# A change to a kernel

A Trainium2 kernel in raw Bass. Each change is traced through the code before it is run; then its result is given, and at the end why.

## The inputs

From the reference program:

~~~python
kernel_name = 'mk_decoder_postln_d1_seqx_r4_4fc5f6'
~~~

The reference program's inputs, by name, type and shape:

~~~text
x: float32 [2, 512, 1024]
ctx_4096: float32 [2, 1024, 1024]
L0_attn_wq: float32 [4096, 1024]
L0_attn_wk: float32 [1024, 1024]
L0_attn_wv: float32 [1024, 1024]
L0_attn_wo: float32 [1024, 4096]
L0_xattn_x1_scale: float32 [1]
L0_xattn_x1_zp: float32 [1]
L0_xattn_x2_scale: float32 [1]
L0_xattn_x2_zp: float32 [1]
L0_ffn_w_gate: float32 [2752, 1024]
L0_ffn_w_up: float32 [2752, 1024]
L0_ffn_w_down: float32 [1024, 2752]
~~~

## The kernel

This version passes the check below. Parts that the changes do not touch are left out, as marked.

~~~python
from contextlib import ExitStack
import concourse.bass as bass
from concourse import mybir
F32 = mybir.dt.float32
F32R = mybir.dt.float32r
BF16 = mybir.dt.bfloat16
U32 = mybir.dt.uint32
U8 = mybir.dt.uint8
I32 = mybir.dt.int32
ALU = mybir.AluOpType
ACT = mybir.ActivationFunctionType
AX_X = mybir.AxisListType.X
P = 128
BATCH, SEQ, DM = 2, 512, 1024
TOK = BATCH * SEQ
TILES = TOK // P
TPB = SEQ // P
DC = DM // P
HQ, HKV, HD = 32, 8, 128
GROUP = HQ // HKV
UNITS = GROUP * BATCH
KCTX = 1024
KC = KCTX // P
FFN = 2752
FC = -(-FFN // P)
REST = FFN - (FC - 1) * P
SAMPLE = 256
HALF = 512
NH = DM // HALF
SCALE = float(HD) ** -0.5
EPS = 1e-5
MASKED = -3.0e38
ROUND = 12582912.0
QMAX = 255.0
LOW_BY_POOL = 6
CENTRE = 128.0
PA11, PS2, PA12, PS3, PS1, PA22, PS4 = range(7)
PRODUCTS = (PA11, PS2, PA12, PS3, PS1, PA22, PS4)
FIRST_ORDER = (PA11, PS1, PA12, PS2, PS3, PA22, PS4)
OPENS = (PA11, PS2, PS1, PA22)
QUADS = (HQ + 2 * HKV) // 2
KH = DC // 2
SLOT_PRODUCTS = ((0, 1, 2), (3, 4, 5), (6, 7, 8), (9, 10, 11), (12,), (13,))
PLAIN_BLOCKS = (PA11, PS1, PA12, PA22)
HEADS_FROM = 2
UNITS_FROM = HQ // 2 + HEADS_FROM
EARLY_STEPS = (0, 3, 6), (2, 5), (1, 4), (0, 3, 6)
EARLY_GU, EARLY_D = 2, 8
EARLY = EARLY_GU + EARLY_D
U_TILES = 3 * FC
def wait(engine, semaphore, count):
    if not isinstance(count, int) or count > 0:
        engine.wait_ge(semaphore, count)
def build(nc, x_rows, x_cols, w_att, ctx_rows, x1_scale, x1_zp, x2_scale, x2_zp, w_gu, w_down, out):
    with ExitStack() as stack:
        def sem(name):
            return stack.enter_context(nc.semaphore(name))
# ... lines 58 to 177 left out
        ps = stack.enter_context(nc.psum_tensor("ps", [P, 8, HALF], F32))
        def bank(i):
            return ps[:, i, :]
# ... lines 181 to 185 left out
        def qt(ap):
            return ap.rearrange("p (a k) -> p a k", a=TPB)
# ... lines 188 to 278 left out
        u_step = sem("u_step")
        u_sized = sem("u_sized")
# ... lines 281 to 312 left out
        k_rows = nc.dram_tensor("k_rows", (HKV, BATCH, P, SEQ), F32).ap()
        v_rows = nc.dram_tensor("v_rows", (HKV, BATCH, P, SEQ), F32).ap()
        q_rows = nc.dram_tensor("q_rows", (HKV, GROUP, BATCH, P, SEQ), F32).ap()
        wo_high = nc.dram_tensor("wo_high", (HKV + 1, GROUP, P, DM), F32).ap()
        wo_low = nc.dram_tensor("wo_low", (HKV + 1, GROUP, P, DM), F32).ap()
        def plain(ap):
            return ap.bitcast(F32)
        def chunk(ap, c):
            return ap[:, c, :]
# ... lines 322 to 329 left out
        BLOCKS = (PA11, PA12, PS3, PS2, PS1, PA22, PS4)
        S_1, C_11 = 1, 2
        S_2, S_3, C_22, C_21, C_12 = range(1, 6)
        def product_count(n, i):
            return n * 7 + (1 + (FIRST_ORDER if isinstance(n, int) and n == 1 else PRODUCTS).index(i) + 1)
        def product_before(n, i):
            if isinstance(n, int) and n < 2:
                return {PA11: 3, PS1: 4, PA12: 7, PA22: 8}.get(i, 0) if n == 1 else 0
            return product_count(n - 1, i) if isinstance(n, int) else n * 7 + (PRODUCTS.index(i) - 5)
        def block_count(n, i):
            if isinstance(n, int) and n == 0:
                return PLAIN_BLOCKS.index(i) + 1
            order = FIRST_ORDER if isinstance(n, int) and n == 1 else BLOCKS
            return n * 7 + (order.index(i) - 2)
        def block_before(n, i):
            if isinstance(n, int):
                return block_count(n - 1, i) if n > 1 else 0
            return n * 7 + (BLOCKS.index(i) - 9)
        def sum_count(n, i):
            order = (PS1, PS3, PS2, PS4) if isinstance(n, int) and n == 1 else (PS3, PS2, PS1, PS4)
            return n * 4 + (order.index(i) - 3)
        def copy_count(n, k):
            return n * 2 + (k + 2)
        def corner_count(n, k):
            return n * 5 + (k - 5)
        X_ORDER = (X11, X12, X21, X22, PS1 + 10, PS2 + 10, PS3 + 10, PA22 + 10)
        def x_count(i, c):
            return X_ORDER.index(i) * KH + c + 1
        def x_operand(block):
            if block == X12:
                return b12_h, b12_l
            i = {X11: PA11, X21: PA12, X22: PS4}[block]
            return xo_h[i], xo_l[i]
        def operand_count(i, c):
            return x_count({PA11: X11, PA12: X21, PS4: X22}.get(i, i + 10), c)
        def x_arrived(engine, block, c):
            if block == X11:
                engine.wait_ge(x_part[block][c], 16)
            elif block == X12:
                engine.wait_ge(x_part[block][c // 2], 32)
            else:
                engine.wait_ge(x_part[block][0], 64)
        def last_product(i):
            return product_count(QUADS - 1, i)
        def x_raw(block, c):
            place_of = {X11: xf_l[PA22], X12: xf_l[PS3], X21: xf_h[PA22], X22: xf_h[PS2]}[block]
            return chunk(place_of, c)
        def a_block(odd, row, half):
            return raw[odd][:, row, half * HALF:(half + 1) * HALF]
        def weight_source(odd, i):
            if i in (PA11, PA12, PA22):
                return a_block(odd, int(i == PA22), int(i != PA11))
            return s2_sum[:, :] if i == PS2 else wf_l[i][:, :]
# ... lines 383 to 388 left out
        def unit(j):
            return j % 2, (j % UNITS) // GROUP, j % GROUP
# ... lines 391 to 396 left out
        def late_product(event):
            return QUADS - 2 + event // 7, PRODUCTS[event % 7]
        OUT_BLOCKS = HKV * 2 * TILES
        TILE_ADDED = [OUT_BLOCKS - 13, OUT_BLOCKS - 12] + [OUT_BLOCKS - 14 + 2 * t for t in range(2, TILES)]
        S1, Z1, S2, Z2, R1, R2, S12, NZ2S, NZ1S, KNZ2, SIZE_G, SIZE_U, SIZE_D, INV_G, INV_U, INV_D, SIZE_G128, SIZE_D128, TOP, TOP128, UNROUND = range(21)
        u_gu = nc.dram_tensor("u_gu", (FC + 10, 2, P, DM), F32).ap()
        u_dn = nc.dram_tensor("u_dn", (FC + 3, P, DM), BF16).ap()
        def is_down(s):
            return s >= EARLY_GU if s < EARLY else (s - EARLY) % UNITS >= 6
        def size_of(s):
            return 2 if is_down(s) else s % 2
# ... lines 408 to 414 left out
        def place_of(s):
            return s % 2 + (2 if s >= EARLY else 0)
        def unit_at(s):
            return f_down[place_of(s)] if is_down(s) else f_unit[place_of(s)]
        def early_tile(n, k):
            if n < UNITS_FROM or n >= UNITS_FROM + len(EARLY_STEPS) or k not in EARLY_STEPS[n - UNITS_FROM]:
                return None
            before = EARLY_STEPS[:n - UNITS_FROM]
            return sum(len(steps) for steps in before) + EARLY_STEPS[n - UNITS_FROM].index(k)
        def param(i):
            return prm[:, i:i + 1]
        CONSTS = 10
        DN_TURNS = (FC - 6) // 4
        assert FC % 4 == 2 and DN_TURNS == TPB
        PAIRS = FC // 2
        def unit_of(m, by_batch):
            return (m % 2, m // 2) if by_batch else (m // 2, m % 2)
        U_STEPS = 3
        U_BANK = [6, 4, 0, 2]
        def ctx_quantised(k):
            return ctx_q[:, k, :]
        def ln_of(k, t):
            return ln[:, k % 2 * 2 + t % 2, :]
        def choose(engine):
            engine.wait_ge(path_chosen, 1)
            return engine.value_load(general[0:1, 0:1], min_val=0, max_val=1)
        block = stack.enter_context(nc.Block())
        @block.sync
        def _(sp):
            def quad_source(n, row):
                if n < HKV:
                    return w_att[2 * n % HKV + row, n // (HKV // 2)]
                head = 2 * (n - HKV) + row
                return w_att[head // GROUP, 2 + head % GROUP]
            def quad_rows(n, row, b):
                if n < HKV:
                    return (k_rows, v_rows)[n // (HKV // 2)][2 * n % HKV + row, b]
                head = 2 * (n - HKV) + row
                return q_rows[head // GROUP, head % GROUP, b]
            def load_quad(n):
                if n > 1:
                    sp.wait_ge(w_low, block_count(n - 2, PA22 if n == 2 else PS4))
                for row in range(2):
                    sp.dma_start(raw[n % 2][:, row, :], quad_source(n, row)).then_inc(raw_loaded[n % 2], 16)
# ... lines 459 to 471 left out
            def wait_kept(quads):
                for kept in (c11_kept, c22_kept, c21_kept, c12_kept):
                    sp.wait_ge(kept, 16 * quads)
            def load_query(g, j):
                par, b, h = unit(j)
                wait(sp, q_low, g * UNITS + j)
                sp.dma_start(q_raw[:, :], q_rows[g if j < UNITS else g + 1, h, b]).then_inc(q_loaded, 16)
            def load_key(g, b):
                wait(sp, k_low, g * BATCH + b)
                sp.dma_start(k_raw[:, :], k_rows[g if b < BATCH else g + 1, b % BATCH]).then_inc(k_loaded, 16)
            def load_value(g, b):
                wait(sp, vt_done, g * BATCH + b)
                sp.dma_start(v_raw[:, :], v_rows[g if b < BATCH else g + 1, b % BATCH]).then_inc(v_loaded, 16)
# ... lines 485 to 492 left out
            def load_head(g, h, e, before):
                if before is not None:
                    sp.wait_ge(wp_low, before)
                sp.dma_start(wp_raw[e][:, :], w_att[g, 6 + h]).then_inc(wp_loaded[e], 16)
            def keep_head(g, h, e, count):
                sp.wait_ge(wp_low, count)
                sp.dma_start(wo_high[g + 1, h], plain(wp_h[e][:, :])).then_inc(wp_kept[e], 16)
                sp.dma_start(wo_low[g + 1, h], plain(wp_l[e][:, :])).then_inc(wp_kept[e], 16)
            def load_tile(g, s):
                sp.dma_start(f_raw[place_of(s)][:, :], tile_of(g, s, w_gu, w_down)).then_inc(fr_loaded[s % 2], 16)
# ... lines 503 to 512 left out
            def tiles_slot(g, j, first, last):
# ... lines 514 to 518 left out
                if j > 0:
                    keep_tile(g, EARLY + j - 1)
                elif not (isinstance(g, int) and g == 1):
                    keep_tile(g - 1, EARLY + UNITS - 1)
                if j + 1 < UNITS:
                    load_tile(g, EARLY + j + 1)
                elif not last:
                    load_tile(g + 1, EARLY)
            def load_context(k, odd):
                if isinstance(k, int):
                    wait(sp, ctx_quant, k - 1)
                sp.dma_start(ctx_raw[:, odd, :], ctx_rows[k]).then_inc(ctx_loaded[odd], 16)
# ... lines 531 to 621 left out
            def load_units(c, k, before):
                if before is not None:
                    sp.wait_ge(u_done, before)
                for i in range(2):
                    sp.dma_start(plain(w_h[:, 2 * k + i, :]), u_gu[c + 10, i]).then_inc(u_loaded[k], 16)
            def load_down(c):
                sp.dma_start(d_unit[:, c, :], u_dn[c + 3]).then_inc(ud_loaded, 16)
# ... lines 629 to 1043 left out
        def _(act):
            def x_split(block, c):
                x_arrived(act, block, c)
                act.activation(chunk(x_operand(block)[0], c), x_raw(block, c), ACT.Copy).then_inc(x_high, 1)
            def x_sum_split(i, c):
                act.wait_ge(x_sum, c + 1 if i == PS1 else KH + 3 * c + 1 + (PS3, PS2, PA22).index(i))
                act.activation(chunk(xo_h[i], c), chunk(xf_l[i], c), ACT.Copy).then_inc(x_high, 1)
            def plain_block(i, row, half, part):
                act.wait_ge(first_raw[part], 16)
                act.activation(wb_h[i][:, :], a_block(0, row, half), ACT.Copy).then_inc(w_high, 1)
            def plain_copy(k, into, dst):
                act.wait_ge(prod_done, 5 + k)
                act.activation(dst[:, :], bank(into), ACT.Copy).then_inc(c1_done, 1)
# ... lines 1057 to 1063 left out
            def first_sum(n):
                act.wait_ge(prod_done, product_count(n, PA11))
                act.wait_ge(c11_kept, n * 16)
                act.activation(c_1[:, :], prod_ps[PA11], ACT.Copy).then_inc(c1_done, 1)
            def first_corner(n):
                act.wait_ge(prod_done, product_count(n, PA12))
                act.wait_ge(sums_done, corner_count(n, S_3))
                act.activation(c_1[:, :], prod_ps[PA12], ACT.Copy).then_inc(c1_done, 1)
# ... lines 1072 to 1085 left out
            def key_high(g, b):
                act.wait_ge(k_loaded, g * BATCH * 16 + (b * 16 + 16))
                wait(act, scores_done, g * UNITS + (b - 1) * GROUP)
                act.activation(k_h[b % BATCH][:, :], k_raw[:, :], ACT.Copy).then_inc(k_high, 1)
            def value_high(g, b):
                act.wait_ge(vt_done, g * BATCH + (b + 1))
                wait(act, pv_done, g * UNITS + (b - 1) * GROUP)
                act.activation(v_h[b][:, :, :], qt(turn_ps), ACT.Copy).then_inc(v_high, 1)
# ... lines 1094 to 1137 left out
            def scale_context(k, odd, loads):
                act.wait_ge(ctx_loaded[odd], loads * 16)
                act.activation(ctx_raw[:, odd, :], ctx_raw[:, odd, :], ACT.Relu,
                               bias=param(Z2), scale=param(R2)).then_inc(ctx_scaled, 1)
            def quantise_context(k, odd):
                act.wait_ge(ctx_rounded, k + 1)
                act.activation(ctx_q[:, k if isinstance(k, int) else bass.ds(k, 1), :], ctx_raw[:, odd, :], ACT.Identity,
                               bias=param(UNROUND)).then_inc(ctx_quant, 1)
            def slot_of(g, j, first, last):
                events = SLOT_PRODUCTS[j] if first and j < 6 else ()
                def late(event):
                    n, i = late_product(event)
                    behind(n, i, n + 1, (n + 1) // 2, (n + 1) % 2, n + 1 < QUADS)
# ... lines 1151 to 1166 left out
                        act.wait_ge(w_low, block_count(QUADS - 2, PS4))
                    key_high(g, j // GROUP + 1)
                if j % GROUP == 0:
                    value_high(g, j // GROUP)
                for k, odd, loads in contexts(g, j, first, last):
                    act.wait_ge(prm_ready, 1)
                    scale_context(k, odd, loads)
                if not first:
                    make_tile(g, EARLY + j)
            plain_block(PA11, 0, 0, 0)
            for c in range(KH):
                x_split(X11, c)
            plain_block(PS1, 1, 0, 1)
            for c in range(KH):
                x_split(X12, c)
            plain_block(PA12, 0, 1, 2)
            plain_block(PA22, 1, 1, 1)
            for block in (X21, X22):
                for c in range(KH):
                    x_split(block, c)
            for c in range(KH):
                x_sum_split(PS1, c)
            block_high(1, 0, 1, PA11)
            plain_copy(0, 0, c_1)
            block_high(1, 0, 1, PS1)
            plain_copy(1, 7, c_3)
            plain_copy(2, 1, c_2)
            block_high(1, 0, 1, PA12)
            block_high(1, 0, 1, PS2)
            plain_copy(3, 6, c_22)
            for c in range(KH):
                x_sum_split(PS2, c)
            first_sum(1)
            block_high(1, 0, 1, PS3)
            for c in range(KH):
                x_sum_split(PS3, c)
            block_high(1, 0, 1, PA22)
            for c in range(KH):
                x_sum_split(PA22, c)
            block_high(1, 0, 1, PS4)
            block_high(2, 1, 0, PA11)
            for i in PRODUCTS[1:]:
                behind(1, i, 2, 1, 0, True)
            with act.Fori(1, HQ // 4 + 1) as r:
                for odd in range(2):
                    for i in PRODUCTS:
                        behind(r * 2 + odd, i, r * 2 + (odd + 1), r + odd, 1 - odd, True)
                        if i in (PS2, PA22):
                            head_high(r * 2 + odd, int(i == PA22))
            act.wait_ge(sizes_ready, 1)
            for e in range(2):
                act.wait_ge(wp_kept[e], 16 * HQ)
            for n in range(UNITS_FROM, QUADS - 4):
                for k, i in enumerate(PRODUCTS):
                    behind(n, i, n + 1, (n + 1) // 2, (n + 1) % 2, True)
                    if early_tile(n, k) is not None:
                        make_tile(None, early_tile(n, k))
            for n in range(QUADS - 4, QUADS - 2):
                for k, i in enumerate(PRODUCTS):
                    behind(n, i, n + 1, (n + 1) // 2, (n + 1) % 2, True)
                    if early_tile(n, k) is not None:
                        make_tile(None, early_tile(n, k))
                if n == QUADS - 4:
                    key_high(0, 0)
                    query_high(0, 0)
            act.wait_ge(fu_checked, EARLY)
            for e in range(2):
                act.wait_ge(fu_kept[e], 16 * EARLY // 2)
            for j in range(UNITS):
                slot_of(0, j, True, False)
            with act.Fori(1, HKV - 1) as g:
                for j in range(UNITS):
                    slot_of(g, j, False, False)
            for j in range(UNITS):
                slot_of(HKV - 1, j, False, True)
            def root(k, t):
                act.wait_ge(ln_var[k], t + 1)
                act.activation(ln_of(k, t)[:, 15:16], ln_of(k, t)[:, 14:15], ACT.Sqrt).then_inc(ln_root[k], 1)
            def normed(k, t):
                act.wait_ge(ln_scale[k], t + 1)
                act.activation(resid[:, t, :], resid[:, t, :], ACT.Identity, bias=ln_of(k, t)[:, 20:21],
                               scale=ln_of(k, t)[:, 19:20]).then_inc(ln_done[k], 1)
            def scale_rows(t):
                act.wait_ge(ln_done[0], t + 1)
                if t == 0:
                    act.wait_ge(misfit_row, 1)
                    for e in range(2):
                        act.wait_ge(fu_kept[e], 16 * U_TILES // 2)
                wait(act, x_quant, t - 1)
                act.activation(x_scaled[:, t % 2, :], resid[:, t, :], ACT.Relu,
                               bias=param(Z1), scale=param(R1)).then_inc(x_scaled_done, 1)
            def copy_turned(t):
                act.wait_ge(xq_turned, t + 1)
                wait(act, cross_done, t - 1)
                act.activation(x_qt[:, t % 2], bank(4).bitcast(BF16).rearrange("p (c q) -> p c q", c=DC),
                               ACT.Copy).then_inc(xq_ready, 1)
            def row_shift(t):
                act.wait_ge(rows_summed, t + 1)
                wait(act, x1_moved, t - 1)
                act.activation(shift[:, t % 2, :], bank(5)[:, 0:1], ACT.Copy, scale=param(NZ2S)).then_inc(shift_ready, 1)
            def columns_high(t):
                act.wait_ge(x2_turned, t + 1)
                if t == 0:
                    act.wait_ge(ctx_quant, BATCH * KC)
                act.activation(xt_h[:, :, t * P:(t + 1) * P], ps[:, 2:4, :].rearrange("p a (c q) -> p (a c) q", q=P),
                               ACT.Copy)
            def columns_whole(t):
                wait(act, x2_low, t)
                act.activation(x2_whole[:, :, :], ps[:, 2:4, :].rearrange("p a (c q) -> p (a c) q", q=P),
                               ACT.Copy).then_inc(x2_copied, 1)
            def slot(i):
                if 4 <= i < TILES + 4:
                    root(1, i - 4)
                if 1 <= i < TILES + 1:
                    normed(0, i - 1)
                if 5 <= i < TILES + 5:
                    columns_high(i - 5)
                if 3 <= i < TILES + 3:
                    row_shift(i - 3)
                if 1 <= i < TILES + 1:
                    scale_rows(i - 1)
                if 2 <= i < TILES + 2:
                    copy_turned(i - 2)
                if 5 <= i < TILES + 5:
                    columns_whole(i - 5)
                if i < TILES:
                    root(0, i)
                if 4 <= i < TILES + 4:
                    normed(1, i - 4)
            g = HKV - 1
            sums_high(g, 6)
            probs_high(g, 7)
            slot(0)
            sums_high(g, 7)
            for i in range(1, TILES + 5):
                slot(i)
            def unit_silu(pair, m, joined):
                n = pair * 4 + m
                act.wait_ge(u_done, n + 1)
                wait(act, u_product, n - 1)
                if isinstance(n, int) and n == 0:
                    act.wait_ge(x_quant, TILES)
                    act.wait_ge(xq_turned, TILES)
                if joined:
                    act.activation(u_act[P - REST:P, 1, :], bank(U_BANK[m])[0:REST, :], ACT.Silu,
                                   scale=param(SIZE_G128)[0:REST, :]).then_inc(u_silu, 1)
                    return
                act.activation(u_act[:, m % 2, :], bank(U_BANK[m]), ACT.Silu, scale=param(SIZE_G128)).then_inc(u_silu, 1)
            def unit_size(pair, m):
                act.wait_ge(u_product, pair * 4 + (m + 1))
                act.activation(u_size[:, m % 2, :], u_val[:, m % 2, :], ACT.Abs).then_inc(u_sized, 1)
            def unit_store(pair, m, by_batch):
                i, b = unit_of(m, by_batch)
                act.wait_ge(u_signed, pair * 4 + (m + 1))
                act.activation(inter[:, pair * 2 + i, b * SEQ:(b + 1) * SEQ], u_size[:, m % 2, :], ACT.Relu,
                               bias=param(TOP), scale=-1.0).then_inc(u_stored, 1)
            def unit_pair(pair, first, last):
                for m in range(4):
                    unit_silu(pair, m, last and m % 2 == 1)
                    unit_size(pair, m)
                    if m > 0:
                        unit_store(pair, m - 1, first or last)
                    elif not first:
                        unit_store(pair - 1, 3, False)
                    if last and m == 2:
                        stage(0)
            def stage(t):
                if t == 0:
                    act.wait_ge(u_stored, 2 * FC - 2)
                if t == 1:
                    act.wait_ge(u_done, 2 * FC)
                    act.wait_ge(u_stored, 2 * FC)
                wait(act, y_done, (t - 1) * NH)
                act.activation(lhs[t % 2][:, :, :], inter[:, :, t * P:(t + 1) * P], ACT.Identity, bias=param(TOP),
                               scale=-1.0).then_inc(lhs_ready, 1)
            def unit_out(t, half):
                n = t * NH + half
                act.wait_ge(y_done, n + 1)
                wait(act, y_added2, n - 1)
                values = bank(U_BANK[t % 2] + half)
                act.activation(y_size[:, half, :], values, ACT.Abs, scale=param(SIZE_D128))
                act.activation(y_sign[:, half, :], values, ACT.Sign).then_inc(y_read, 1)
            def gate_act(pair, m):
                n = pair * 4 + m
                act.wait_ge(gu_done, n + 1)
                wait(act, v_done, n - 1)
                act.activation(silu[:, m % 2, :], bank(2 * m), ACT.Silu, scale=1.0 / 128.0).then_inc(silu_done, 1)
                act.wait_ge(bounded, n + 1)
                i, b = m % 2, m // 2
                act.activation(inter[:, pair * 2 + i, b * SEQ:(b + 1) * SEQ], act_i[:, m % 2, :], ACT.Relu,
                               bias=param(TOP), scale=-1.0).then_inc(inter_done, 1)
            def gate_act_pair(pair, last):
                for m in range(4):
                    gate_act(pair, m)
                    if m >= 2 and not last:
                        for i in range(2):
                            act.wait_ge(f_loaded[i], pair * 32 + (32 + 16 * (m - 2) + 16))
                            act.activation(w_h[:, 2 * (m - 2) + i, :], w_raw[:, i, :], ACT.Copy).then_inc(f_high, 1)
            def down_high(part, c, i, slot, fresh):
                n = c + part * FC
                act.wait_ge(d_loaded[i], (c - i) * 8 + (part * FC * 8 + 16))
                if fresh and part == 0:
                    act.wait_ge(gu_done, 2 * FC - 1 + c // 2)
                elif fresh and c == 3:
                    act.wait_ge(down_done, TPB)
                elif fresh:
                    act.wait_ge(d_used, FC - 3 + c)
                else:
                    act.wait_ge(d_used, c + (part * (FC - 1) - 3))
                act.activation(w_h[:, slot, :], w_raw[:, i, :], ACT.Copy).then_inc(d_high, 1)
                if part == 0 and fresh:
                    act.wait_ge(inter_done, 2 * FC)
                act.activation(xt_h[:, slot, 0:SEQ], inter[:, c, part * SEQ:(part + 1) * SEQ], ACT.Identity,
                               bias=param(TOP128), scale=-128.0).then_inc(inter_ready, 1)
            def copy_left(part, t):
                act.wait_ge(down_done, part * TPB + t + 1)
                if part == 1 and t == 0:
                    act.wait_ge(g_done, TPB)
                act.activation(dn_v[:, t, 0:HALF], bank(t * NH), ACT.Copy).then_inc(dn_left, 1)
            def general_root(n):
                act.wait_ge(g_var, n + 1)
                act.activation(ln[:, 0, 15:16], ln[:, 0, 14:15], ACT.Sqrt).then_inc(g_root, 1)
            path = choose(act)
            with act.If(path == 0):
                unit_pair(0, True, False)
                with act.Fori(1, PAIRS - 1) as pair:
                    unit_pair(pair, False, False)
                unit_pair(PAIRS - 1, False, True)
                unit_store(PAIRS - 1, 3, True)
                stage(1)
                for t in range(TILES):
                    unit_out(t, 0)
                    if t > 0:
                        root(2, t - 1)
                    unit_out(t, 1)
                    if t + 2 < TILES:
                        stage(t + 2)
                    if t > 0:
                        normed(2, t - 1)
                root(2, TILES - 1)
            with act.Else():
                act.wait_ge(wo_done, OUT_BLOCKS)
                for c in range(2):
                    for i in range(2):
                        act.wait_ge(f_loaded[i], c * 16 + 16)
                        act.activation(w_h[:, 2 * c + i, :], w_raw[:, i, :], ACT.Copy).then_inc(f_high, 1)
                gate_act_pair(0, False)
                with act.Fori(1, FC // 2 - 1) as pair:
                    gate_act_pair(pair, False)
                gate_act_pair(FC // 2 - 1, True)
                for part in range(2):
                    off = part * (FC % 4)
                    for c in range(4):
                        if part == 1 and c == 3:
                            for t in range(TPB):
                                copy_left(0, t)
                        down_high(part, c, c % 2, (c + off) % 4, True)
                    with act.Fori(0, DN_TURNS) as r:
                        for k in range(4):
                            down_high(part, r * 4 + (4 + k), k % 2, (k + off) % 4, False)
                        if part == 1:
                            general_root(r)
                    for c in range(FC - 2, FC):
                        down_high(part, c, c % 2, (c + off) % 4, False)
                for t in range(TPB):
                    copy_left(1, t)
                for t in range(TPB):
                    general_root(TPB + t)
        @block.gpsimd
        def _(pool):
            pool.memset(ident[:, :], 0.0).then_inc(consts, 1)
            pool.memset(later[:, :], 1.0).then_inc(consts, 1)
            pool.memset(ones_bf[:, :], 1.0).then_inc(consts, 1)
            pool.memset(masked[:, :], 0.0).then_inc(consts, 1)
            pool.memset(upto[:, :], 1.0).then_inc(consts, 1)
            pool.wait_ge(consts, 5)
            pool.affine_select(out=ident[:, :], in_=ident[:, :], compare_op=ALU.not_equal, fill=1.0, base=0,
                               pattern=[[-1, P]], channel_multiplier=1).then_inc(consts, 1)
            pool.affine_select(out=later[:, :], in_=later[:, :], compare_op=ALU.is_gt, fill=0.0, base=0,
                               pattern=[[1, P]], channel_multiplier=-1).then_inc(consts, 1)
            pool.affine_select(out=masked[:, :], in_=masked[:, :], compare_op=ALU.is_ge, fill=MASKED, base=0,
                               pattern=[[-1, P]], channel_multiplier=1).then_inc(consts, 1)
            pool.affine_select(out=upto[:, :], in_=upto[:, :], compare_op=ALU.is_ge, fill=0.0, base=0,
                               pattern=[[1, P]], channel_multiplier=-1).then_inc(consts, 1)
            pool.wait_ge(consts, CONSTS - 1)
            pool.tensor_copy(ident_bf[:, :], ident[:, :]).then_inc(consts, 1)
            def block_low(n, odd, i):
                pool.wait_ge(w_high, block_count(n, i))
                if i == PS3:
                    pool.wait_ge(w_sum, sum_count(n, PS2))
                pool.tensor_tensor(wb_l[i][:, :], weight_source(odd, i), plain(wb_h[i][:, :]), ALU.subtract).then_inc(w_low, 1)
            def behind(n1, odd1, i):
                if i != PS2:
                    block_low(n1, odd1, i)
                if i == PS3:
                    block_low(n1, odd1, PS2)
            def plain_low(i, row, half):
                pool.wait_ge(w_high, block_count(0, i))
                pool.tensor_tensor(wb_l[i][:, :], a_block(0, row, half), plain(wb_h[i][:, :]), ALU.subtract).then_inc(w_low, 1)
            def head_low(n, e):
                pool.wait_ge(wp_high, n * 2 + (e + 1 - 2 * HEADS_FROM))
                pool.tensor_tensor(wp_l[e][:, :], wp_raw[e][:, :], plain(wp_h[e][:, :]), ALU.subtract).then_inc(wp_low, 1)
            def query_low(g, j):
                n = g * UNITS + j
                pool.wait_ge(q_high, n + 1)
                pool.tensor_tensor(q_l[:, j % 2, :], q_raw[:, :], plain(q_h[:, j % 2, :]), ALU.subtract).then_inc(q_low, 1)
            def key_low(g, b):
                pool.wait_ge(k_high, g * BATCH + (b + 1))
                pool.tensor_tensor(k_l[b % BATCH][:, :], k_raw[:, :], plain(k_h[b % BATCH][:, :]), ALU.subtract).then_inc(k_low, 1)
            def mask_probs(g, j):
                n = g * UNITS + j
                pool.wait_ge(p_low, n + 1)
                wait(pool, pv_done, n)
                pool.tensor_tensor(pm_l[:, :, 0, :], pt_l[:, :, :].bitcast(F32),
                                   upto[:, :].unsqueeze(1).to_broadcast([P, TPB, P]), ALU.mult)
                pool.affine_select(out=pm_h[:, :, 0, :], in_=pt_h[:, :, :].bitcast(F32), compare_op=ALU.is_ge,
                                   fill=0.0, base=0, pattern=[[0, TPB], [1, P]], channel_multiplier=-1)
                for src, dst in ((pt_h, pm_h), (pt_l, pm_l)):
                    last = pool.affine_select(out=dst[:, 0:TPB - 1, 1, :], in_=src[:, 1:TPB, :].bitcast(F32),
                                              compare_op=ALU.is_gt, fill=0.0, base=0,
                                              pattern=[[0, TPB - 1], [-1, P]], channel_multiplier=1)
                last.then_inc(p_masked, 1)
            def slot_of(g, j, first, last):
                events = SLOT_PRODUCTS[j] if first and j < 6 else ()
                if not (last and j == UNITS - 1):
# ... lines 1492 to 1561 left out
            def gate_up_low(slot, i, f):
                pool.wait_ge(f_high, f + 1)
                pool.tensor_tensor(w_l[:, slot, :], w_raw[:, i, :], w_h[:, slot, :].bitcast(F32),
                                   ALU.subtract).then_inc(f_low, 1)
            def down_low(part, c, i, slot):
                pool.wait_ge(d_high, c + (part * FC + 1))
                pool.tensor_tensor(w_l[:, slot, :], w_raw[:, i, :], w_h[:, slot, :].bitcast(F32),
                                   ALU.subtract).then_inc(d_low, 1)
# ... lines 1570 to 1585 left out
        def _(dve):
# ... lines 1587 to 1599 left out
            def x_rest(block, c):
                h, l = x_operand(block)
                dve.wait_ge(x_high, x_count(block, c))
                dve.tensor_tensor(chunk(l, c), x_raw(block, c), plain(chunk(h, c)), ALU.subtract).then_inc(x_low, 1)
            def x_sum_rest(i, c):
                dve.wait_ge(x_high, operand_count(i, c))
                dve.tensor_tensor(chunk(xo_l[i], c), chunk(xf_l[i], c), plain(chunk(xo_h[i], c)), ALU.subtract).then_inc(x_low, 1)
# ... lines 1607 to 1654 left out
            def value_low(g, b):
                dve.wait_ge(v_high, g * BATCH + (b + 1))
                dve.tensor_tensor(v_l[b][:, :, :], qt(turn_ps), plain(v_h[b][:, :, :]), ALU.subtract).then_inc(v_low, 1)
# ... lines 1658 to 1677 left out
            def probs_low(g, j):
                dve.wait_ge(p_high, g * UNITS + (j + 1))
                dve.tensor_tensor(pt_l[:, :, :], qt(turn_ps), plain(pt_h[:, :, :]), ALU.subtract).then_inc(p_low, 1)
            def sums_low(g, j):
                par, b, h = unit(j)
                dve.wait_ge(o_high, g * UNITS + (j + 1))
                dve.tensor_tensor(o_l[b][:, h, :], o_ps, plain(o_h[b][:, h, :]), ALU.subtract).then_inc(o_low, 1)
            def add_product(m, source, t, half):
                cols = slice(half * HALF, (half + 1) * HALF)
                dve.wait_ge(wo_done, m + 1)
                dve.tensor_tensor(resid[:, t, cols], source, resid[:, t, cols], ALU.add).then_inc(y_added, 1)
# ... lines 1689 to 1695 left out
            def add_half(t, half):
                add_product(OUT_BLOCKS - 2 * (TILES - t) + half, y_ps[2 + half], t, half)
# ... lines 1698 to 1708 left out
            def add_misfits(n, s):
                dve.wait_ge(fu_checked, n + 1)
                wait(dve, fu_added, n)
                dve.tensor_tensor(misfits[:, 0:1], misfits[:, 0:1], misfits[:, 1 + s % 2:2 + s % 2], ALU.add).then_inc(fu_added, 1)
# ... lines 1713 to 1721 left out
            def round_context(k, odd):
                dve.wait_ge(ctx_scaled, k + 1)
                dve.tensor_scalar(ctx_raw[:, odd, :], ctx_raw[:, odd, :], QMAX, ROUND, ALU.min,
                                  ALU.add).then_inc(ctx_rounded, 1)
            def slot_of(g, j, first, last):
                events = SLOT_PRODUCTS[j] if first and j < 6 else ()
                def late(event):
                    n, i = late_product(event)
                    behind(n, i, n + 1, (n + 1) // 2, (n + 1) % 2, n + 1 < QUADS)
# ... lines 1731 to 1791 left out
                slot_of(0, j, True, False)
            dve.wait_ge(prm_loaded, 64)
            dve.reciprocal(param(R1), param(S1))
            dve.reciprocal(param(R2), param(S2))
            dve.tensor_tensor(param(S12), param(S1), param(S2), ALU.mult).then_inc(prm_step, 1)
            dve.tensor_scalar(param(NZ1S), param(Z1), -1.0, CENTRE, ALU.mult, ALU.add).then_inc(prm_step, 1)
            dve.tensor_scalar(param(NZ2S), param(Z2), -1.0, CENTRE, ALU.mult, ALU.add).then_inc(prm_step, 1)
            dve.wait_ge(prm_step, 3)
            for i in (NZ1S, NZ2S):
                dve.tensor_tensor(param(i), param(i), param(S12), ALU.mult)
            dve.memset(param(TOP), 127.0)
            dve.memset(param(TOP128), 127.0 * 128.0)
            dve.memset(param(UNROUND), -(ROUND + CENTRE))
            dve.tensor_scalar(param(KNZ2), param(Z2), -float(KCTX), CENTRE * KCTX, ALU.mult, ALU.add).then_inc(prm_ready, 1)
            with dve.Fori(1, HKV - 1) as g:
                for j in range(UNITS):
                    slot_of(g, j, False, False)
            for j in range(UNITS):
                slot_of(HKV - 1, j, False, True)
            def context_sums(b):
                dve.wait_ge(sum_done, (b + 1) * NH)
                dve.wait_ge(ctx_quant, BATCH * KC)
                dve.tensor_scalar(ctx_sum[:, b, :], ps[:, 2:4, :].rearrange("p a n -> p (a n)"),
                                  param(KNZ2), param(NZ1S), ALU.add, ALU.mult).then_inc(sum_ready, 1)
            LN_STEPS = 7
            def ln_half(k, t, half):
                if 0 <= t < TILES:
                    if half == 0:
                        wait(dve, ln_done[k], t - 1)
                    cols = slice(half * HALF, (half + 1) * HALF)
                    dve.bn_stats(ln_of(k, t)[:, half * 6:(half + 1) * 6], resid[:, t, cols]).then_inc(ln_step[k], 1)
            def ln_variance(k, t):
                if 0 <= t < TILES:
                    small = ln_of(k, t)
                    dve.wait_ge(ln_step[k], t * LN_STEPS + 2)
                    dve.bn_aggr(small[:, 12:14], small[:, 0:12]).then_inc(ln_step[k], 1)
                    dve.wait_ge(ln_step[k], t * LN_STEPS + 3)
                    dve.tensor_scalar(small[:, 14:15], small[:, 13:14], EPS, None, ALU.add).then_inc(ln_var[k], 1)
            def ln_link(k, t, i):
                if 0 <= t < TILES:
                    small = ln_of(k, t)
                    mean, var, root, r0 = small[:, 12:13], small[:, 14:15], small[:, 15:16], small[:, 16:17]
                    sq, corr, inv, offset = small[:, 17:18], small[:, 18:19], small[:, 19:20], small[:, 20:21]
                    if i == 0:
                        dve.wait_ge(ln_root[k], t + 1)
                        dve.reciprocal(r0, root).then_inc(ln_step[k], 1)
                    else:
                        dve.wait_ge(ln_step[k], t * LN_STEPS + 3 + i)
                    if i == 1:
                        dve.scalar_tensor_tensor(out=sq, in0=r0, scalar=r0, in1=var, op0=ALU.mult,
                                                 op1=ALU.mult).then_inc(ln_step[k], 1)
                    if i == 2:
                        dve.tensor_scalar(corr, sq, -0.5, 1.5, ALU.mult, ALU.add).then_inc(ln_step[k], 1)
                    if i == 3:
                        dve.tensor_tensor(inv, r0, corr, ALU.mult).then_inc(ln_step[k], 1)
                    if i == 4:
                        dve.scalar_tensor_tensor(out=offset, in0=mean, scalar=-1.0, in1=inv, op0=ALU.mult,
                                                 op1=ALU.mult).then_inc(ln_scale[k], 1)
            def round_rows(t):
                dve.wait_ge(x_scaled_done, t + 1)
                dve.tensor_scalar(x_scaled[:, t % 2, :], x_scaled[:, t % 2, :], QMAX, ROUND, ALU.min,
                                  ALU.add).then_inc(x_rounded, 1)
            def cross_add(t):
                dve.wait_ge(cross_done, t + 1)
                dve.wait_ge(x1_moved, t + 1)
                dve.scalar_tensor_tensor(out=resid[:, t, :], in0=ps[:, 0:2, :].rearrange("p a n -> p (a n)"),
                                         scalar=param(S12), in1=resid[:, t, :], op0=ALU.mult,
                                         op1=ALU.add).then_inc(cross_added, 1)
                dve.wait_ge(cross_added, t + 1)
            def choose_path():
                dve.wait_ge(misfit_sum, 1)
                dve.tensor_scalar(general[:, :], bank(0)[:, 0:1], 1.0, None, ALU.min).then_inc(path_chosen, 1)
            def columns_low(t):
                dve.wait_ge(x2_copied, t + 1)
                rows = slice(t * P, (t + 1) * P)
                dve.tensor_tensor(xt_l[:, :, rows], x2_whole[:, :, :], xt_h[:, :, rows].bitcast(F32),
                                  ALU.subtract).then_inc(x2_low, 1)
            def slot(i):
                if i == 2:
                    choose_path()
                if 4 <= i < TILES + 4:
                    cross_add(i - 4)
                ln_link(0, i - 1, 0)
                ln_half(1, i - 4, 0)
                ln_link(0, i - 1, 1)
                ln_half(1, i - 4, 1)
                ln_link(0, i - 1, 2)
                ln_variance(1, i - 4)
                if i == 2:
                    context_sums(1)
                ln_link(0, i - 1, 3)
                for half in range(NH):
                    if 2 <= i < TILES - 2:
                        add_half(i + 2, half)
                    if half == 0:
                        ln_link(0, i - 1, 4)
                ln_link(1, i - 4, 0)
                if i < TILES:
                    dve.wait_ge(y_added, TILE_ADDED[i])
                ln_half(0, i, 0)
                ln_link(1, i - 4, 1)
                ln_half(0, i, 1)
                ln_link(1, i - 4, 2)
                ln_variance(0, i)
                ln_link(1, i - 4, 3)
                ln_link(1, i - 4, 4)
                if 1 <= i < TILES + 1:
                    round_rows(i - 1)
                if LOW_BY_POOL + 5 <= i < TILES + 5:
                    columns_low(i - 5)
            dve.wait_ge(fu_checked, U_TILES)
            dve.wait_ge(fu_added, U_TILES - 1)
            dve.tensor_reduce(misfit[:, :], misfits[:, :], AX_X, ALU.max).then_inc(misfit_row, 1)
            g = HKV - 1
            for half in range(NH):
                add_half(2, half)
            sums_low(g, 6)
            probs_low(g, 7)
            context_sums(0)
            slot(0)
            for half in range(NH):
                add_half(3, half)
            sums_low(g, 7)
            for i in range(1, 4):
                slot(i)
            for i in range(4, TILES + 5):
                slot(i)
            def size(dst, value):
                return dve.scalar_tensor_tensor(out=dst, in0=value, scalar=-1.0, in1=value, op0=ALU.mult, op1=ALU.max)
            def rounded_up(dst, rounded, sizes):
                return dve.scalar_tensor_tensor(out=dst, in0=rounded, scalar=ROUND, in1=sizes, op0=ALU.subtract, op1=ALU.is_gt)
            def integer_part(dst, rounded, up):
                return dve.scalar_tensor_tensor(out=dst, in0=rounded, scalar=ROUND, in1=up, op0=ALU.subtract, op1=ALU.subtract)
            def with_sign(dst, sizes, signed):
                return dve.scalar_tensor_tensor(out=dst.bitcast(U32), in0=signed.bitcast(U32), scalar=0x80000000,
                                                in1=sizes.bitcast(U32), op0=ALU.bitwise_and, op1=ALU.bitwise_or)
            def unit_product(pair, m, joined):
                n = pair * 4 + m
                dve.wait_ge(u_silu, n + 1)
                if joined:
                    dve.scalar_tensor_tensor(out=u_val[P - REST:P, 1, :], in0=bank(U_BANK[m])[REST:P, :],
                                             scalar=param(SIZE_U)[REST:P, :], in1=u_act[P - REST:P, 1, :],
                                             op0=ALU.mult, op1=ALU.mult).then_inc(u_product, 1)
                    return
                dve.scalar_tensor_tensor(out=u_val[:, m % 2, :], in0=bank(U_BANK[m] + 1), scalar=param(SIZE_U),
                                         in1=u_act[:, m % 2, :], op0=ALU.mult, op1=ALU.mult).then_inc(u_product, 1)
            def unit_truncate(pair, m):
                n = pair * 4 + m
                sizes = u_size[:, m % 2, :]
                def then(k, instruction):
                    instruction.then_inc(u_step, 1)
                    dve.wait_ge(u_step, n * U_STEPS + k)
                dve.wait_ge(u_sized, n + 1)
                then(1, dve.tensor_scalar(u_round[:, :], sizes, 128.0, ROUND, ALU.min, ALU.add))
                then(2, rounded_up(sizes, u_round[:, :], sizes))
                then(3, integer_part(sizes, u_round[:, :], sizes))
                with_sign(sizes, sizes, u_val[:, m % 2, :]).then_inc(u_signed, 1)
            def unit_pair(pair, first, last):
                for m in range(4):
                    unit_product(pair, m, last and m % 2 == 1)
                    if m > 0:
                        unit_truncate(pair, m - 1)
                    elif not first:
                        unit_truncate(pair - 1, 3)
            Y_STEPS = 4
            def unit_finish(t, half):
                n = t * NH + half
                cols = slice(half * HALF, (half + 1) * HALF)
                sizes, rounded, whole = y_size[:, half, :], y_round[:, half, :], y_int[:, half, :]
                def then(k, instruction):
                    instruction.then_inc(y_step, 1)
                    if half == 0:
                        ln_link(2, t - 1, k - 1)
                    dve.wait_ge(y_step, n * Y_STEPS + k)
                dve.wait_ge(y_read, n + 1)
                then(1, dve.tensor_scalar(rounded, sizes, 128.0, ROUND, ALU.min, ALU.add))
                then(2, rounded_up(whole, rounded, sizes))
                then(3, integer_part(whole, rounded, whole))
                then(4, dve.tensor_tensor(whole, whole, y_sign[:, half, :], ALU.mult))
                dve.scalar_tensor_tensor(out=resid[:, t, cols], in0=whole, scalar=127.0, in1=resid[:, t, cols],
                                         op0=ALU.min, op1=ALU.add).then_inc(y_added2, 1)
                if half == 0:
                    ln_link(2, t - 1, Y_STEPS)
                dve.wait_ge(y_added2, n + 1)
                ln_half(2, t, half)
            def truncate(pair, m):
                n = pair * 4 + m
                dve.wait_ge(silu_done, n + 1)
                dve.tensor_tensor(act_v[:, m % 2, :], silu[:, m % 2, :], bank(2 * m + 1), ALU.mult).then_inc(v_done, 1)
                dve.wait_ge(v_done, n + 1)
                def then(k, instruction):
                    instruction.then_inc(trunc_step, 1)
                    dve.wait_ge(trunc_step, n * TRUNC_STEPS + k)
                then(1, size(act_a[:, :], act_v[:, m % 2, :]))
                then(2, dve.tensor_scalar(act_r[:, :], act_a[:, :], 128.0, ROUND, ALU.min, ALU.add))
                then(3, rounded_up(act_d[:, :], act_r[:, :], act_a[:, :]))
                then(4, integer_part(act_d[:, :], act_r[:, :], act_d[:, :]))
                then(5, with_sign(act_d[:, :], act_d[:, :], act_v[:, m % 2, :]))
                wait(dve, inter_done, n - 1)
                dve.tensor_scalar(act_i[:, m % 2, :], act_d[:, :], 127.0, None, ALU.min).then_inc(bounded, 1)
            TRUNC_STEPS = 5
            def copy_right(part, t):
                dve.wait_ge(down_done, part * TPB + t + 1)
                dve.tensor_copy(dn_v[:, t, HALF:DM], bank(t * NH + 1)).then_inc(dn_right, 1)
            DN_STEPS = 6
            G_STEPS = 6
            def finish(n, t):
                def then(k, instruction):
                    instruction.then_inc(trunc_step, 1)
                    dve.wait_ge(trunc_step, 2 * FC * TRUNC_STEPS + n * (DN_STEPS + G_STEPS) + k)
                value = dn_v[:, t, :]
                then(1, size(dn_a[:, :], value))
                then(2, dve.tensor_scalar(dn_r[:, :], dn_a[:, :], 128.0, ROUND, ALU.min, ALU.add))
                then(3, rounded_up(dn_d[:, :], dn_r[:, :], dn_a[:, :]))
                then(4, integer_part(dn_d[:, :], dn_r[:, :], dn_d[:, :]))
                then(5, with_sign(dn_d[:, :], dn_d[:, :], value))
                then(6, dve.scalar_tensor_tensor(out=resid[:, n, :], in0=dn_d[:, :], scalar=127.0, in1=resid[:, n, :],
                                                 op0=ALU.min, op1=ALU.add))
                x = resid[:, n, :]
                def after(k, instruction):
                    instruction.then_inc(trunc_step, 1)
                    dve.wait_ge(trunc_step, 2 * FC * TRUNC_STEPS + n * (DN_STEPS + G_STEPS) + (DN_STEPS + k))
                small = ln[:, 0, :]
                mean, var, root, r0 = small[:, 12:13], small[:, 14:15], small[:, 15:16], small[:, 16:17]
                sq, corr, inv = small[:, 17:18], small[:, 18:19], small[:, 19:20]
                dve.bn_stats(small[:, 0:6], x[:, 0:HALF])
                after(1, dve.bn_stats(small[:, 6:12], x[:, HALF:DM]))
                after(2, dve.bn_aggr(small[:, 12:14], small[:, 0:12]))
                dve.tensor_scalar(var, small[:, 13:14], EPS, None, ALU.add).then_inc(g_var, 1)
                dve.wait_ge(g_root, n + 1)
                after(3, dve.reciprocal(r0, root))
                after(4, dve.scalar_tensor_tensor(out=sq, in0=r0, scalar=r0, in1=var, op0=ALU.mult, op1=ALU.mult))
                after(5, dve.tensor_scalar(corr, sq, -0.5, 1.5, ALU.mult, ALU.add))
                after(6, dve.tensor_tensor(inv, r0, corr, ALU.mult))
                dve.tensor_scalar(x, x, mean, inv, ALU.subtract, ALU.mult).then_inc(g_done, 1)
            path = choose(dve)
            with dve.If(path == 0):
                unit_pair(0, True, False)
                with dve.Fori(1, PAIRS - 1) as pair:
                    unit_pair(pair, False, False)
                unit_pair(PAIRS - 1, False, True)
                unit_truncate(PAIRS - 1, 3)
                for t in range(TILES):
                    for half in range(NH):
                        unit_finish(t, half)
                    ln_variance(2, t)
                t = TILES - 1
                for i in range(5):
                    ln_link(2, t, i)
                dve.wait_ge(ln_scale[2], TILES)
                dve.tensor_scalar(resid[:, t, :], resid[:, t, :], ln_of(2, t)[:, 19:20], ln_of(2, t)[:, 20:21], ALU.mult,
                                  ALU.add).then_inc(ln_done[2], 1)
            with dve.Else():
                for m in range(4):
                    truncate(0, m)
                with dve.Fori(1, FC // 2) as pair:
                    for m in range(4):
                        truncate(pair, m)
                for part in range(2):
                    for t in range(TPB):
                        copy_right(part, t)
                    dve.wait_ge(dn_left, (part + 1) * TPB)
                    dve.wait_ge(dn_right, (part + 1) * TPB)
                    for t in range(TPB):
                        finish(part * TPB + t, t)
def kernel(x, ctx_4096, L0_attn_wq, L0_attn_wk, L0_attn_wv, L0_attn_wo, L0_xattn_x1_scale, L0_xattn_x1_zp,
           L0_xattn_x2_scale, L0_xattn_x2_zp, L0_ffn_w_gate, L0_ffn_w_up, L0_ffn_w_down):
    import numpy as np
    import concourse.bacc as bacc
    from concourse.bass_utils import run_bass_kernel_spmd
    x = np.asarray(x)
    wq, wk, wv, wo = (np.asarray(a) for a in (L0_attn_wq, L0_attn_wk, L0_attn_wv, L0_attn_wo))
    gate, up, down = (np.asarray(a) for a in (L0_ffn_w_gate, L0_ffn_w_up, L0_ffn_w_down))
    def by_depth(w):
        n = w.shape[0] // P
        return w.reshape(n, P, DC, P).transpose(0, 3, 2, 1).reshape(n, P, DM)
    q_tiles = by_depth(wq).reshape(HKV, GROUP, P, DM)
    k_tiles = by_depth(wk).reshape(HKV, 1, P, DM)
    v_tiles = by_depth(wv).reshape(HKV, 1, P, DM)
    o_tiles = wo.T.reshape(HKV, GROUP, P, DM)
    pad = ((0, FC * P - FFN), (0, 0))
    arrays = {
        "x_rows": x.reshape(TILES, P, DM),
        "x_cols": x.reshape(TOK, DM).T.reshape(DC, P, TOK),
        "w_att": np.concatenate([k_tiles, v_tiles, q_tiles, o_tiles], axis=1),
        "ctx_rows": np.asarray(ctx_4096).reshape(BATCH * KC, P, KCTX),
        "x1_scale": np.asarray(L0_xattn_x1_scale),
        "x1_zp": np.asarray(L0_xattn_x1_zp),
        "x2_scale": np.asarray(L0_xattn_x2_scale),
        "x2_zp": np.asarray(L0_xattn_x2_zp),
        "w_gu": np.stack([by_depth(np.pad(gate, pad)), by_depth(np.pad(up, pad))], axis=1),
        "w_down": np.pad(down.T, pad).reshape(FC, P, DM),
    }
    arrays = {n: np.ascontiguousarray(a) for n, a in arrays.items()}
    nc = bacc.Bacc("TRN2", target_bir_lowering=False, num_devices=1)
    args = [nc.dram_tensor(n, a.shape, mybir.dt.from_np(a.dtype), kind="ExternalInput").ap() for n, a in arrays.items()]
    out = nc.dram_tensor("out", (TILES, P, DM), F32, kind="ExternalOutput").ap()
    build(nc, *args, out)
    r = run_bass_kernel_spmd(nc, [arrays], core_ids=[0])
    return r.results[0]["out"].reshape(BATCH, SEQ, DM)
~~~

## The check

Each version is built for the chip and then run in the instruction-level simulator with its race detector on. The run must end, and the outputs must be finite and agree with the reference within bounds. A version can fail by a data race, a semaphore race, a deadlock, NaN or inf, wrong values, a read of memory that it has not written, or a refusal by the build. The simulator fills memory that was never written with NaN and refuses most reads of bytes that still belong to an earlier tile.

## Change 1, to the kernel above

~~~diff
--- before.py
+++ after.py
@@ -1324,11 +1324,12 @@
                 for m in range(4):
                     unit_silu(pair, m, last and m % 2 == 1)
                     unit_size(pair, m)
-                    if m > 0:
+                    if m > 0 and not (last and m == 2):
                         unit_store(pair, m - 1, first or last)
                     elif not first:
                         unit_store(pair - 1, 3, False)
-                    if last and m == 2:
+                    if last and m == 1:
+                        unit_store(pair, 1, True)
                         stage(0)
             def stage(t):
                 if t == 0:
@@ -1949,10 +1950,12 @@
             def unit_pair(pair, first, last):
                 for m in range(4):
                     unit_product(pair, m, last and m % 2 == 1)
-                    if m > 0:
+                    if m > 0 and not (last and m == 2):
                         unit_truncate(pair, m - 1)
                     elif not first:
                         unit_truncate(pair - 1, 3)
+                    if last and m == 1:
+                        unit_truncate(pair, 1)
             Y_STEPS = 4
             def unit_finish(t, half):
                 n = t * NH + half
~~~

### Trace

1. The diff, in order.
   - Act `unit_pair`: the test on `unit_store(pair, m - 1, ...)` gains `and not (last and m == 2)`. The `elif not first:` below it stays.
   - Act `unit_pair`: at `last and m == 1` it adds `unit_store(pair, 1, True)` and calls `stage(0)` there instead of at m == 2. Touched: `u_size`, `inter`, `u_signed`, `u_stored`, `lhs`.
   - DVE `unit_pair`: the same condition guards `unit_truncate(pair, m - 1)`, and `unit_truncate(pair, 1)` is added at `last and m == 1`. Touched: `u_size`, `u_round`, `u_step`, `u_signed`.

2. Constants. FC = ceil(2752/128) = 22, so PAIRS = 11; the last call has pair 10, n = 40..43. `first` is False there. Pair 0 and pairs 1 to 9 have `last` False, so their schedule is unchanged.

3. Does the early stage deadlock? Act at m = 1 runs silu(41), size(41), store(10,0), store(10,1), then `stage(0)` with `u_stored >= 2 * FC - 2` = 42. Before it, 39 stores come from earlier calls, one is (9,3) at m = 0, and two are (10,0) and (10,1): 42. DVE at m = 1 does product(41), truncate(10,0), truncate(10,1), giving `u_signed` 42. Product(42) needs `u_silu` 43, which comes later on Act, but truncate(10,1) precedes it. No cycle appears in the printed lines. `wait(act, y_done, (t - 1) * NH)` is nonpositive at t = 0 and is skipped.

4. Is the operand order of the moved pair sound? store(10,1) waits `u_signed >= 42`, met by truncate(10,1), and reads `u_size[:, 1, :]`. Since `stage(0)` waits for its increment, that read is finished before silu(42) is issued. The move itself is ordered.

5. What runs at m == 2 of the last pair? `m > 0 and not (last and m == 2)` is False. Control then falls to `elif not first:`, which is True. Act therefore issues `unit_store(9, 3, False)` a second time, and DVE issues `unit_truncate(9, 3)` a second time.

6. The repeated truncate, n = 39, m % 2 = 1. `u_sized >= 40` already holds. Its slot, `u_size[:, 1, :]`, now holds the finished values of (10,1). `u_step` stands at 42 * 3 = 126, while `then` waits for 39 * 3 + k = 118, 119, 120. All three pass at once. So `rounded_up` reads `u_round` with no effective wait behind the `tensor_scalar` that writes it. The Trainium skill states that the automatic DRAIN after every VectorE op does not make a same-engine read-after-write safe and that a semaphore between the two ops removes the stale read; these waits no longer supply it.

7. The repeated store on Act. It follows size(10,2), which waits `u_product >= 43`; then it waits `u_signed >= 40`, already true with 42. It reads `u_size[:, 1, :]`. DVE, straight after product(42), writes that same slot through `rounded_up`, `integer_part` and `with_sign`. Is any wait between the two? Act waits only for the product that precedes the repeated truncate, and DVE waits only for old counts. Nothing orders this Act read against those DVE writes. That is a cross-engine race.

8. The repeated store also overwrites `inter[:, 19, 512:1024]` (unit_of(3, False) = (1, 1)) with data from (10,1), which would be wrong values in batch 1.

9. Later counts are ahead by one. The repeat raises `u_signed` to 43, so store(10,2), which waits for 43, can read `u_size[:, 0, :]` while truncate(10,2) writes it. truncate(10,2) waits for `u_step` 127 to 129, already supplied by the repeat, so its steps are unguarded too. `stage(1)` waits `u_stored >= 44`, now met by 42 + repeat + store(10,2), one store before (10,3).

10. Could it be a semaphore race instead? `u_step` and `u_signed` rise only on DVE and `u_stored` only on Act in the printed lines, so each is fed by one in-order queue. The early waits show up as unordered memory accesses.

11. All this lies in the `path == 0` branch. The choice depends on `misfits`, whose computing lines are left out; that branch is the evident main path. The overlaps of steps 6 and 7 are met first and do not depend on schedule luck; the wrong `inter` values come only later. The forecast is a data race on `u_size`/`u_round` in the last pair.

Verdict before the run: it fails with a data race (chance of passing: 4 in 100).

### Result

The version failed with a data race.

~~~text
RaceCondition: Single-core race (core 0)
READ(u_round_181) without proper synchronization with prior op WRITE(u_round_181) which is DVE instruction #1453, but this READ is only synchronized with DVE instructions through #1451.
Prior Instruction I-10150 : DVE TensorScalarPtr wait:S[u_sized]>=40 out=[dt.float32@u_round_181_set:[[512, 128], [1, 512]]] in=[dt.float32@u_size_180_set+512:[[1024, 128], [1, 512]], 128, 12582912] op0=AluOpType.min reverse0=False op1=AluOpType.add reverse1=False apply_transpose=False is_tensor_scalar_addr=False is_scalar_tensor_tensor=False is_tensor_tensor_scan=False negate_second_output=False  update:S[u_step]++1
Current Instruction I-10152 : DVE TensorScalarPtr wait:S[u_step]>=118 out=[dt.float32@u_size_180_set+512:[[1024, 128], [1, 512]]] in=[dt.float32@u_round_181_set:[[512, 128], [1, 512]], 12582912, dt.float32@u_size_180_set+512:[[1024, 128], [1, 512]]] op0=AluOpType.subtract reverse0=False op1=AluOpType.is_gt reverse1=False apply_transpose=False is_tensor_scalar_addr=False is_scalar_tensor_tensor=True is_tensor_tensor_scan=False negate_second_output=False  update:S[u_step]++1
~~~

## Trying a fix

Steps 5 and 6 found it: #1453, waiting `u_sized` >= 40, is the second `unit_truncate(9, 3)`, and the `u_round` reader's `u_step` >= 118 is stale. The repair must confine that fallback to m == 0, on DVE and in Act's matching `unit_store` branch.

~~~diff
--- before.py
+++ after.py
@@ -1327,5 +1327,5 @@
                     if m > 0 and not (last and m == 2):
                         unit_store(pair, m - 1, first or last)
-                    elif not first:
+                    elif m == 0 and not first:
                         unit_store(pair - 1, 3, False)
                     if last and m == 1:
@@ -1953,5 +1953,5 @@
                     if m > 0 and not (last and m == 2):
                         unit_truncate(pair, m - 1)
-                    elif not first:
+                    elif m == 0 and not first:
                         unit_truncate(pair - 1, 3)
                     if last and m == 1:
~~~

Each unit is truncated and stored once again, in ascending order, so `u_step`, `u_signed` and `u_stored` match their waits: 42 before `stage(0)`, 44 before `stage(1)`. The remaining risk is the earlier `stage(0)`: it now follows `u_done` >= 42 instead of 43, and the storage of `lhs` and the TensorE readers are left out. A buffer shared with `lhs[0]` could still be in use there. A pass is more likely than not. Chance of passing: 79 in 100.

The patched version passed the check.

The run confirms that the `elif` cured the fault and that the earlier `stage(0)` passes in the simulator; the patched version was not run on a chip. It adds no wait and keeps the whole change. The Act hunk was not tested alone: the message concerned only DVE. The forecast's risk of a buffer shared with `lhs[0]`, a guess at left-out lines, did not show. The printed lines show no other place to mend.

## Why change 1 failed

The deciding rule is the checker's: a read must be synchronised with the earlier write it depends on, on the same engine too. Before the change each n ran once, in ascending order, so the target `n * U_STEPS + k` on `u_step` could be reached only once the first k steps of that n had finished. A repeat of an old n finds its targets already met.

A chip could read stale data here: the Trainium skill (VectorE: DVE Perf Modes) measures stale same-engine reads on VectorE without a semaphore, though not for this exact pair. By the code, Act's repeated store also overwrites `inter[:, 19, 512:1024]` from the wrong slot contents (not run).

The trace in hindsight. Steps 5 and 6 decided it, and the message bears them out. The cross-engine race of step 7, the overwrite of step 8 and the shifted counts of step 9 follow from the code but were not seen, since the checker stopped first; the patched version has none of them, because the repeats are gone. The pass also supports steps 3 and 4: the early `stage(0)` and the moved store of (10,1) complete in the simulator. Step 11 rested on left-out lines for the branch; the message shows that the `path == 0` code ran.

To carry over. When a condition that heads an `if`/`elif` chain is narrowed, check which branch the excluded case now reaches. If that repeats a step with absolute semaphore targets, its waits are already met and order nothing.
